# A four-layer network of attention, experts and convolution over 4096 tokens

A Trainium2 kernel in Tile, and a series of changes to it. Each change is traced through the code, then its result is given.

The residual stream stays in SBUF as eight tiles `x[b]` of 512 tokens each, and `layer0`, `layer1` and `late` add to it in turn. `late` runs 64 frames, eight per block; a typical frame issues the `scores`, `context`, `output`, `queries` and `values` of the attention, and hooks named "P", "V", "G" and "E" slip layer-3 steps of earlier blocks between them. TensorE fills PSUM tiles of the tags "two", "one", "c" and "o"; ScalarE and VectorE drain them, GpSimd takes some SBUF arithmetic, and DMAs move gates and results. Under `tc.manual_schedule()` the instructions go out as the code writes them. Tile adds the semaphores and gives a tile its slot at its first write, once the previous holder's accesses are done.

## The inputs

The reference program's inputs, by name, type and shape:

~~~text
L0_attn_x: float32 [8, 512, 128]
L0_attn_Wq: float32 [128, 128]
L0_attn_gq: float32 [128]
L0_attn_bq: float32 [128]
L0_attn_Wk: float32 [128, 128]
L0_attn_gk: float32 [128]
L0_attn_bk: float32 [128]
L0_attn_Wv: float32 [128, 128]
L0_attn_gv: float32 [128]
L0_attn_bv: float32 [128]
L0_attn_Wp: float32 [128, 128]
L0_attn_bp: float32 [128]
L0_ffn_Wm: float32 [128, 128]
L0_ffn_bm: float32 [128]
L0_ffn_expert_emb: float32 [16, 16]
L0_ffn_W1: float32 [16, 16, 64]
L0_ffn_b1: float32 [16, 64]
L0_ffn_W2: float32 [16, 64, 16]
L0_ffn_b2: float32 [16, 16]
L0_ffn_Wo: float32 [128, 128]
L0_ffn_bo: float32 [128]
L1_attn_w_qkv: float32 [384, 128]
L1_attn_w_out: float32 [128, 128]
L1_ffn_index_b: int32 [256]
L1_ffn_index_t: int32 [256]
L1_ffn_sw1: float32 [64, 128]
L1_ffn_sb1: float32 [64]
L1_ffn_sw2: float32 [64, 128]
L1_ffn_sb2: float32 [64]
L1_ffn_sw3: float32 [128, 64]
L1_ffn_sb3: float32 [128]
L1_ffn_s_ln_g: float32 [64]
L1_ffn_s_ln_b: float32 [64]
L1_ffn_sg_w: float32 [1, 128]
L1_ffn_sg_b: float32 [1]
L1_ffn_eg_w: float32 [8, 128]
L1_ffn_eg_b: float32 [8]
L1_ffn_exp_bias: float32 [8]
L1_ffn_ew1: float32 [8, 64, 128]
L1_ffn_eb1: float32 [8, 64]
L1_ffn_ew2: float32 [8, 64, 128]
L1_ffn_eb2: float32 [8, 64]
L1_ffn_ew3: float32 [8, 128, 64]
L1_ffn_eb3: float32 [8, 128]
L1_ffn_sel_ln_g: float32 [64]
L1_ffn_sel_ln_b: float32 [64]
L2_attn_q_w: float32 [16, 64, 128]
L2_attn_q_b: float32 [16, 1, 64]
L2_attn_k_w: float32 [16, 64, 128]
L2_attn_k_b: float32 [16, 1, 64]
L2_attn_v_w: float32 [16, 64, 128]
L2_attn_v_b: float32 [16, 1, 64]
L2_attn_l_w: float32 [128, 1024]
L2_attn_l_b: float32 [1, 128]
L2_ffn_expert_weights: float32 [1024, 2]
L2_ffn_expert_indices: int32 [1024, 2]
L2_ffn_w1_A: float32 [512, 128]
L2_ffn_w1_B: float32 [512, 512]
L2_ffn_w2_A: float32 [512, 512]
L2_ffn_w2_B: float32 [512, 128]
L3_attn_W1: float32 [128, 128]
L3_attn_W2: float32 [128, 128]
L3_attn_bias: float32 [128]
L3_attn_embeddings_table: float32 [21, 128]
L3_ffn_w_gate: float32 [352, 128]
L3_ffn_w_up: float32 [352, 128]
L3_ffn_w_down: float32 [128, 352]
~~~

## The kernel

This version passes the check below. Parts that the changes do not touch are left out, as marked.

~~~python
from types import SimpleNamespace
from contextlib import ExitStack, contextmanager
import numpy as np
import concourse.bacc as bacc
import concourse.bass as bass
import concourse.tile as tile
from concourse import mybir
from concourse.bass_utils import run_bass_kernel_spmd
F32 = mybir.dt.float32
I32 = mybir.dt.int32
U32 = mybir.dt.uint32
AF = mybir.ActivationFunctionType
ALU = mybir.AluOpType
AX = mybir.AxisListType
P = 128
D = 128
NB = 8
TB = 512
J = TB // P
NT = NB * J
EPS = 1e-5
def _constants():
# ... lines 23 to 41 left out
def _layout(w):
# ... lines 43 to 53 left out
    blobs["f0"] = {
        "wm": w["L0_ffn_Wm"],
        "bm": w["L0_ffn_bm"][:, None],
        "emb": np.tile(w["L0_ffn_expert_emb"], (8, 1)),
        "w1": np.tile(w["L0_ffn_W1"].transpose(1, 0, 2).reshape(16, 1024), (8, 1)),
        "b1": np.tile(w["L0_ffn_b1"].T, (2, 1)),
        "w2": np.tile(w["L0_ffn_W2"].transpose(1, 0, 2).reshape(64, 256), (2, 1)),
        "b2": np.tile(w["L0_ffn_b2"].T, (8, 1)),
# ... lines 62 to 129 left out
def body(ctx, tc, dram, spans, x_in, ib, it, ic, ei, out):
    nc = tc.nc
    const = ctx.enter_context(tc.tile_pool(name="const", bufs=1))
    resid = ctx.enter_context(tc.tile_pool(name="resid", bufs=1))
    stat = ctx.enter_context(tc.tile_pool(name="stat", bufs=3))
    norm = ctx.enter_context(tc.tile_pool(name="norm", bufs=2))
    banks = {}
    @contextmanager
    def psum(tags):
        with tc.tile_pool(
            name="psum", bufs=1, space=bass.MemoryType.PSUM, reuse_waits="tile"
        ) as pool:
            banks.update(pool=pool, tags=tags)
            yield
    def bank2():
        return banks["pool"].tile([P, 2, TB], F32, tag="two", name="ps2", bufs=banks["tags"]["two"])
    def bank3():
        return banks["pool"].tile([P, 3, TB], F32, tag="three", name="ps3", bufs=banks["tags"]["three"])
    def bank(tag="one"):
        if tag == "one" and "own" in banks:
            return banks["own"]
        return banks["pool"].tile([P, TB], F32, tag=tag, name="ps1", bufs=banks["tags"][tag])
    early = ExitStack()
    first = early.enter_context(tc.tile_pool(name="first", bufs=1))
    def load(blob, engine, pool=const):
        rows, cols = dram[blob].shape
        t = pool.tile([rows, cols], F32, tag=f"blob_{blob}", name=f"blob_{blob}")
        engine.dma_start(t, dram[blob])
        return {k: t[:, lo:hi] for k, (lo, hi) in spans[blob].items()}
    x = [resid.tile([P, J, D], F32, tag=f"x{b}", name=f"x{b}") for b in range(NB)]
# ... lines 160 to 166 left out
    bc_t = const.tile([P, n_bc], F32, tag="blob_bc", name="blob_bc")
# ... lines 168 to 171 left out
    idx_bc = first.tile([P, 2, 256], I32, tag="idx_bc", name="idx_bc")
    idx_col = first.tile([P, 2, 2], I32, tag="idx_col", name="idx_col")
# ... lines 174 to 176 left out
    exp_i = first.tile([P, 8, 2], I32, tag="exp_i", name="exp_i")
# ... lines 178 to 182 left out
    ones = const.tile([1, P], F32, tag="ones", name="ones")
    nc.vector.memset(ones, 1.0)
    half = const.tile([P, 64], F32, tag="half", name="half")
# ... lines 186 to 196 left out
    def mm(out_, lhs, rhs, start=True, stop=True):
        nc.tensor.matmul(out_, lhs, rhs, start=start, stop=stop)
    def by_token(terms, bias, width=D, tiles=J):
# ... lines 200 to 208 left out
        return pv
    def add_to_residual(b, pv):
        nc.vector.tensor_tensor(x[b], x[b], pv, ALU.add)
    def cols(t, j):
        return t[:, j * P : (j + 1) * P]
    def layer0():
        with ExitStack() as st:
            once = st.enter_context(tc.tile_pool(name="f0c", bufs=1))
            w1 = once.tile([P, 16, 2, 64], F32, tag="w1", name="w1")
            w2 = once.tile([P, 16, 2, 16], F32, tag="w2", name="w2")
            emb = once.tile([P, 8, 16], F32, tag="emb", name="emb")
            emb_f = emb.rearrange("p h e -> p (h e)")
            h = once.tile([P, NB, TB], F32, tag="h", name="h")
            acc = once.tile([P, NB, TB], F32, tag="acc", name="acc")
            depth = once.tile([P, NB, TB], F32, tag="depth", name="depth")
            gates = [tc.dram_tile([P, TB], F32, name=f"gates{b}") for b in range(NB)]
            G = J * 8
# ... lines 226 to 229 left out
            def over(v):
                return v.unsqueeze(2).to_broadcast(wide)
            def by_expert(v, b):
                return v[:, b, :].rearrange("p (g e) -> p g e", e=16)
            def small(tag):
                return once.tile([P, G], F32, tag=tag, name=tag)
            def big(tag):
                return once.tile(wide, F32, tag=tag, name=tag)
            def expand():
# ... lines 239 to 258 left out
                )
            def stats(b):
                l0[b]["by"] = stats_of(x[b], J)
            def scale(b):
                l0[b]["xn"] = xn = norm.tile([P, J, D], F32, tag="xn", name="xn")
# ... lines 264 to 271 left out
            def turned(b):
# ... lines 273 to 275 left out
                l0[b]["xt"] = norm.tile([P, TB], F32, tag="xt", name="xt")
# ... lines 277 to 283 left out
            def batch_norm():
                bmv = hp.tile([P, 3, 2], F32, tag="bmv", name="bmv")
                r3, sc, bi, ms = (
                    hp.tile([P, 3], F32, tag=tag, name=tag) for tag in ("r3", "sc", "bi", "ms")
# ... lines 288 to 303 left out
            def turn_v(b):
# ... lines 305 to 307 left out
                l0[b]["vt"] = ap.tile([P, TB], F32, tag="vt", name="vt")
                nc.vector.tensor_copy(l0[b]["vt"], ps)
            def gram(b):
# ... lines 311 to 314 left out
                l0[b]["vv"] = ap.tile([P, P], F32, tag="vv", name="vv")
# ... lines 316 to 318 left out
            def gram_out(b):
                ps = bank()
                mm(ps[:, :P], l0[b]["vv"], a0["wp"])
                l0[b]["m"] = ap.tile([P, P], F32, tag="m", name="m")
# ... lines 323 to 330 left out
            def logits(b):
# ... lines 332 to 335 left out
                mx = stat.tile([P, G], F32, tag="mx", name="mx")
# ... lines 337 to 383 left out
            with (
                tc.tile_pool(name="a0h", bufs=1) as hp,
                tc.tile_pool(name="a0", bufs=2) as ap,
                psum({"one": 8}),
                tc.manual_schedule(),
            ):
                hs = [hp.tile([P, NB, TB], F32, tag=f"h{k}", name=f"h{k}") for k in range(3)]
                bst = [hp.tile([P, NB, 6], F32, tag=f"bst{k}", name=f"bst{k}") for k in range(3)]
# ... lines 392 to 431 left out
            wp = st.enter_context(tc.tile_pool(name="f0", bufs=2))
            def spread(b, k):
                gs = wp.tile([P, 4, TB], F32, tag="gs", name="gs", bufs=3)
# ... lines 435 to 441 left out
            def first_half(b, e):
                hm = wp.tile([P, 4, TB], F32, tag="hm", name="hm", bufs=3)
# ... lines 444 to 455 left out
            def second_half(b, e, hm, gs):
# ... lines 457 to 463 left out
                pr = acc[:, b, :] if e == 0 else wp.tile([P, TB], F32, tag="pr", name="pr")
# ... lines 465 to 476 left out
            def places():
                for name, src, n, dst in (("fb", idx_bc, 256, at_row), ("fc", idx_col, 2, at_col)):
                    f = once.tile([P, 2, n], F32, tag=name, name=name)
                    neg = once.tile([P, n], F32, tag=name + "n", name=name + "n")
# ... lines 481 to 490 left out
                hit = once.tile([P, 256], F32, tag="fbn", name="hit")
# ... lines 492 to 513 left out
            with tc.manual_schedule():
# ... lines 515 to 531 left out
                def fetch(done):
                    k = len(gs)
                    if k < 4 * NB and k // 4 in written and (k < 3 or 4 * (k - 2) <= done):
                        gs[k] = spread(k // 4, k % 4)
# ... lines 536 to 547 left out
                for n in range(len(units) + 2):
                    first(n)
                    banks["own"] = threes[(n + 1) % 2][:, 0, :]
                    b, e = units[min(n, len(units) - 1)]
                    if e == 4 and b > 0:
                        finish(b - 1)
                    else:
                        side("P", n)
                    banks.pop("own")
# ... lines 557 to 562 left out
    at_row = first.tile([P, 256], F32, tag="at_row", name="at_row")
    rest = first.tile([P, NT], F32, tag="rest", name="rest")
    at_col = const.tile([P, 2], F32, tag="at_col", name="at_col")
    at_int = first.tile([P, 2], U32, tag="at_int", name="at_int")
    by_rows = tc.dram_tile([NT * P, D], F32, name="by_rows")
    inv = const.tile([P, NT], F32, tag="inv", name="inv")
    val = const.tile([P, 2, D], F32, tag="val", name="val")
    def stats_of(src, n):
        s6 = stat.tile([P, J, 6], F32, tag="s6", name="s6")
        mv = stat.tile([P, J, 2], F32, tag="mv", name="mv")
        rs = stat.tile([P, J], F32, tag="rs", name="rs")
        nb = stat.tile([P, J], F32, tag="nb", name="nb")
        for j in range(n):
            nc.vector.bn_stats(s6[:, j, :], src[:, j, :])
        for j in range(n):
            nc.vector.bn_aggr(mv[:, j, :], s6[:, j, :])
        nc.vector.tensor_scalar(nb[:, :n], mv[:, :n, 0], -1.0, None, ALU.mult)
        rstd_(rs[:, :n], mv[:, :n, 1])
        nc.gpsimd.tensor_tensor(nb[:, :n], nb[:, :n], rs[:, :n], ALU.mult)
        return nb, rs
    def scaled(dst, src, by, n, j0=0):
# ... lines 584 to 592 left out
    t = [{} for _ in range(NB)]
    def stats(b):
        t[b]["by"] = stats_of(x[b], J)
    def scale(b, part=(0, J)):
        if part[0] == 0:
            t[b]["xn"] = norm.tile([P, J, D], F32, tag="xn", name="xn")
        scaled(t[b]["xn"], x[b], t[b]["by"], part[1], part[0])
    def turned(pool, tag, src, bufs=2):
# ... lines 601 to 603 left out
        dst = pool.tile([P, TB], F32, tag=tag, name=tag, bufs=bufs)
        nc.scalar.copy(dst, ps)
        return dst
    def turn_(b):
        t[b]["xt"] = turned(norm, "xt", t[b]["xn"])
# ... lines 609 to 619 left out
    def put_rows(b, pool, engine, tag=None):
        put = pool.tile([P, 4 if tag else 2, TB], F32, tag=tag or "put", name="put")
        for m in range(2):
            engine.tensor_scalar(
                put[:, m, :], c["iota512"], float(b * TB), at_col[:, m : m + 1], ALU.add, ALU.is_equal
            )
        return put
    def keep_clock(n):
        ps = bank()
        for _ in range(n):
            mm(cols(ps, 0), ident, ident)
    def put_product(put):
        return by_token([(lambda j, m=m: cols(put[:, m, :], j), val[:, m, :]) for m in range(2)], None)
    def scaled_add(b, pv, by):
        for j in range(J):
            t = b * J + j
            nc.vector.scalar_tensor_tensor(
                x[b][:, j, :], pv[:, j, :], by[:, t : t + 1], x[b][:, j, :], ALU.mult, ALU.add
            )
    def layer1():
        with tc.tile_pool(name="l1", bufs=2) as wp, tc.tile_pool(name="l1c", bufs=1) as once:
            zts = [once.tile([65, TB], F32, tag=f"zt{i}", name="zt") for i in range(3)]
            def exponential(tag, src, shape):
                ex = wp.tile(shape, F32, tag=f"ex{tag}", name="ex")
                re = wp.tile(shape, F32, tag=f"re{tag}", name="re")
# ... lines 645 to 651 left out
            def q_map(b):
                ex, re = t[b]["eq"]
                t[b]["q"] = wp.tile([P, TB], F32, tag="q", name="q")
                nc.gpsimd.tensor_scalar(ex, ex, 1.0, None, ALU.min)
                nc.gpsimd.tensor_tensor(t[b]["q"], ex, re, ALU.add)
            def project_kv(b):
# ... lines 658 to 662 left out
                t[b]["v"] = v = wp.tile([P, J, P + 1], F32, tag="v", name="v")
                nc.scalar.copy(v[:, :, :P], pkv[:, :, P:])
            def k_map(b):
                ex, re = t[b]["ek"]
                t[b]["k"] = wp.tile([P, J, P], F32, tag="k", name="k")
                nc.vector.scalar_tensor_tensor(t[b]["k"], ex, 1.0, re, ALU.min, ALU.add)
                nc.gpsimd.memset(t[b]["v"][:, :, P : P + 1], 1.0)
            def gather(b):
# ... lines 671 to 679 left out
                t[b]["kv"] = kv = wp.tile([P, P + 16], F32, tag="kv", name="kv")
                kc = wp.tile([P, 1], F32, tag="kc", name="kc")
# ... lines 682 to 684 left out
            def attend(b):
# ... lines 686 to 695 left out
                dn = wp.tile([P, 2, 2, 16], F32, tag="dn", name="dn")
                nc.vector.tensor_scalar(dn, pv[:, :, :, P:], 1e-6, None, ALU.add)
                nc.vector.reciprocal(dn, dn)
                t[b]["o"] = o = wp.tile([P, J, P], F32, tag="o", name="o")
# ... lines 700 to 706 left out
            def turn_o(b):
# ... lines 708 to 710 left out
                t[b]["ot"] = wp.tile([P, TB], F32, tag="ot", name="ot")
                nc.scalar.copy(t[b]["ot"], ps)
            def output(b):
                ot = t[b]["ot"]
                add_to_residual(b, by_token([(lambda j: cols(ot, j), l1["wout"])], None))
            def f_stats(b):
                t[b]["fby"] = stats_of(x[b], J)
            def f_scale(b):
                t[b]["fxn"] = wp.tile([P, J, D], F32, tag="fxn", name="fxn")
# ... lines 720 to 725 left out
            def gated(z, pv, n):
                s = wp.tile([P, J, 64], F32, tag="s", name="s")
                nc.scalar.activation(s[:, :n, :], pv[:, :, :64], AF.Tanh, scale=0.5)
                def rest_of_it():
                    nc.vector.scalar_tensor_tensor(
                        s[:, :n, :], s[:, :n, :], 1.0, pv[:, :, :64], ALU.add, ALU.mult
                    )
                    nc.vector.scalar_tensor_tensor(
                        z, s[:, :n, :], 0.5, pv[:, :, 64:], ALU.mult, ALU.mult
                    )
                return rest_of_it
            def f_product(b):
                fxt = t[b]["fxt"]
                pv = by_token([(lambda j: cols(fxt, j), l1["sw12"])], bc["sb12"][0:1, :])
                t[b]["z"] = wp.tile([P, J, 64], F32, tag="z", name="z", bufs=4)
# ... lines 741 to 744 left out
            def z_stats(b):
                t[b]["zby"] = stats_of(t[b]["z"], J)
            def z_scale(b):
                t[b]["zn"] = wp.tile([P, J, 64], F32, tag="zn", name="zn")
                scaled(t[b]["zn"], t[b]["z"], t[b]["zby"], J)
# ... lines 750 to 760 left out
            def z_turn(b):
                z_turned(t[b]["zn"], b % 2, J)
# ... lines 763 to 766 left out
            def z_out_by_three(b):
                zt = zts[b % 2]
                pv = by_token([(lambda j: cols(zt, j), l1["sw3"][:65])], None)
                zo = wp.tile([P, J, D], F32, tag="zo", name="zo", bufs=1)
# ... lines 771 to 782 left out
            def chosen_rows():
                for m in range(2):
                    c_["row", m] = row = once.tile([P, D], F32, tag=f"row{m}", name="row")
# ... lines 786 to 788 left out
            def chosen_products():
                xm = once.tile([P, 256], F32, tag="xm", name="xm")
# ... lines 791 to 804 left out
                c_["sc"] = sc = once.tile([P, 2, 9], F32, tag="sc9", name="sc9")
                nc.scalar.activation(sc, g9, AF.Tanh, scale=0.5)
                for m in range(2):
# ... lines 808 to 810 left out
                    s = once.tile([P, TB], F32, tag=f"se{m}", name="se")
                    nc.scalar.activation(s, two[:, 0, :], AF.Tanh, scale=0.5)
                    c_["s", m] = s
                c_["zs"] = once.tile([P, 4, 64], F32, tag="zs", name="zs")
                pz = by_token([(lambda j: cols(xm, j), l1["sw12"])], bc["sb12"][0:1, :], tiles=2)
                c_["gated"] = gated(c_["zs"][:, 2:, :], pz, 2)
            def chosen_gates():
                sc = c_["sc"]
                wide = [P, 2, 8]
                biased = once.tile(wide, F32, tag="biased", name="biased")
                c_["one"] = one = once.tile(wide, F32, tag="one", name="one")
                sel = once.tile(wide, F32, tag="sel", name="sel")
                at_f = once.tile([P, 2], F32, tag="at_f", name="at_f")
                score = once.tile([P, 2], F32, tag="score", name="score")
# ... lines 825 to 827 left out
                for m in range(2):
                    top = wp.tile([P, 8], F32, tag="top", name="top")
                    at = wp.tile([P, 8], U32, tag="at", name="at")
# ... lines 831 to 855 left out
            def chosen_mix():
                score = c_["score"]
                mix = once.tile([P, 2, 2], F32, tag="mix", name="mix")
# ... lines 859 to 861 left out
                c_["pick"] = pick = once.tile([P, 2, 8], F32, tag="pick", name="pick")
# ... lines 863 to 868 left out
                c_["pickt"] = pickt = once.tile([8, 256], F32, tag="pickt", name="pickt")
                nc.scalar.copy(pickt, pp[:8, :256])
            def chosen_scale():
                c_["zn"] = zn = once.tile([P, 4, 64], F32, tag="znc", name="znc")
# ... lines 873 to 882 left out
            def chosen_turn():
# ... lines 884 to 886 left out
                for m in range(2):
                    ze = wp.tile([P, 8, 64], F32, tag="ze", name="ze")
# ... lines 889 to 898 left out
                    zte = wp.tile([P, TB], F32, tag="zte", name="zte")
                    nc.scalar.copy(zte, pt)
                    pts.append(zte)
            def chosen_out():
# ... lines 903 to 909 left out
                for m in range(2):
                    pom = po[:, m * D : (m + 1) * D]
                    for i in range(4):
                        mm(
                            pom,
                            cols(pts[m], i),
                            cols(l1["ew3"], i),
                            start=(m == 0 and i == 0),
                            stop=False,
                        )
# ... lines 920 to 926 left out
                nc.vector.tensor_tensor(
                    val, val, po[:, : 2 * D].rearrange("p (m d) -> p m d", m=2), ALU.add
                )
            def chosen_put():
                scaled_add(0, put_product(c_["put"]), inv)
            stages = (
                (f_stats, -3),
# ... lines 934 to 937 left out
                (project_q, 0),
                (stats, 2),
                (attend, -1),
                (f_scale, -3),
# ... lines 942 to 953 left out
            with tc.manual_schedule():
                nc.scalar.activation(
                    stat.tile([P, J], F32, tag="nb", name="nb")[:, :1], half[:, :1], AF.Exp
                )
                for zt in zts:
                    nc.gpsimd.memset(zt[64:65, :], 1.0)
                for i in range(NB):
                    for f, lag in stages:
                        if 0 <= i + lag < NB and (f, i) != (turn_, 0):
                            f(i + lag)
                gather(7)
# ... lines 965 to 1007 left out
                z_out_by_three(4)
                t[6]["gated"]()
                z_stats(6)
                f_product(7)
# ... lines 1012 to 1014 left out
                chosen_turn()
                t[7]["gated"]()
                z_scale(5)
                c_["put"] = put_rows(0, wp, nc.vector)
                z_turn(5)
                chosen_out()
                z_stats(7)
# ... lines 1022 to 1028 left out
                xn = norm.tile([P, J, D], F32, tag="xn", name="xn")
                scaled(xn, x[0], by, J)
                nc.gpsimd.tensor_tensor(
                    x[0], x[0], bc["lb"].unsqueeze(1).to_broadcast([P, J, D]), ALU.add
                )
                keep_clock(6)
                t[0]["next"] = turned(norm, "xt", xn)
                z_scale(7)
                z_turn(7)
# ... lines 1038 to 1048 left out
    def fp4_scale(pool, src, blocks, bufs=1):
        shape = [P, blocks, 16]
        s3 = src.rearrange("p (n k) -> p n k", k=16)
        sc = pool.tile([P, blocks], F32, tag=f"fsc{blocks}", name="fsc", bufs=bufs)
        rc = pool.tile([P, blocks], F32, tag=f"frc{blocks}", name="frc", bufs=bufs)
        a = pool.tile(shape, F32, tag=f"fa{blocks}", name="fa", bufs=bufs)
# ... lines 1055 to 1061 left out
    def fp4_round(pool, dst, sc, a, blocks):
        shape = [P, blocks, 16]
        m = pool.tile(shape, F32, tag=f"fm{blocks}", name="fm")
# ... lines 1065 to 1078 left out
    def late_weights(wp):
        for name in ("gate", "up", "down"):
            n = I3 if name == "down" else 3 * D
            wq = wp.tile([P, 3 * D], F32, tag="wq", name="wq_" + name, bufs=1)
# ... lines 1083 to 1089 left out
            if name == "down":
                for i, w in chunks:
                    nc.tensor.transpose(ps[:w, i * P : (i + 1) * P], wq[:, i * P : i * P + w], ident)
                wt["down"] = const.tile([P, 3, P], F32, tag="wd", name="wd")
# ... lines 1094 to 1097 left out
            else:
                for i, w in chunks:
                    nc.tensor.transpose(ps[:, i * P : i * P + w], cols(wq, i)[:w], ident[:w, :w])
                wt[name] = const.tile([P, I3], F32, tag="wt_" + name, name="wt_" + name)
                nc.vector.tensor_copy(wt[name], ps[:, :I3])
            yield "V"
        ef = wp.tile([P, 8, 2], F32, tag="ef", name="ef", bufs=1)
        nc.vector.tensor_copy(ef, exp_i)
        ew = l3w["ew"].rearrange("p (t k) -> p t k", t=8)
        gk = wp.tile([P, 8, 2, 8], F32, tag="gk", name="gk", bufs=1)
# ... lines 1108 to 1114 left out
        gate = wp.tile([P, 8, 8], F32, tag="gate", name="gate", bufs=1)
# ... lines 1116 to 1120 left out
        gt = norm.tile([P, J, D], F32, tag="xn", name="gt")[:64, 0, :]
# ... lines 1122 to 1127 left out
    def late():
        with tc.tile_pool(name="a2", bufs=2) as wp, tc.tile_pool(name="l3", bufs=1) as lp:
            N = NB * 8
            qb = wp.tile([P, 8], F32, tag="qb", name="qb", bufs=1)
            xts, vs_, qks, exs, outs = {}, {}, {}, {}, {}
            steps = {}
            def at(frame, hook, *fs):
                steps.setdefault((frame, hook), []).extend(fs)
            def hook(frame, kind):
                for f in steps.pop((frame, kind), ()):
                    f()
            def norm_steps(b, dst, bias=None, part=(0, J)):
# ... lines 1140 to 1142 left out
                def stats():
                    s6 = stat.tile([P, J, 6], F32, tag="s6", name="s6")
                    t["mv"] = mv = stat.tile([P, J, 2], F32, tag="mv", name="mv")
                    t["rs"] = rs = stat.tile([P, J], F32, tag="rs", name="rs")
# ... lines 1147 to 1150 left out
                    t["nb"] = nb = stat.tile([P, J], F32, tag="nb", name="nb")
# ... lines 1152 to 1154 left out
                def scale():
                    rs, nb = t["rs"], t["nb"]
                    t["xn"] = xn = norm.tile([P, J, D], F32, tag="xn", name="xn")
# ... lines 1158 to 1172 left out
                def turn_():
# ... lines 1174 to 1176 left out
                    nc.scalar.copy(dst(), ps[:, part[0] * P : part[1] * P])
                return stats, scale, turn_, t
            def new_xt(b):
                def make():
                    xts[b] = wp.tile([P, TB], F32, tag="xt", name="xt")
                    return xts[b]
                return make
            def values(n):
                if n < N:
                    b, cc = divmod(n, 8)
                    ps = bank()
                    pv = ps.rearrange("p (j n) -> p j n", j=J)
                    for j in range(J):
                        mm(
                            pv[:, j, :],
                            cols(xts[b], j),
                            cols(a2["v"], cc),
                            start=(j == 0),
                            stop=(j == J - 1),
                        )
                    vs_[n] = v = wp.tile([P, J, P], F32, tag="v", name="v")
                    bias = cols(bc["vb"], cc).unsqueeze(1).to_broadcast([P, J, P])
                    nc.vector.tensor_tensor(v, pv, bias, ALU.add)
            def queries(n):
                if n < N:
                    b, cc = divmod(n, 8)
                    pq, pk = bank(), bank()
                    mm(pq, cols(a2["q"], cc), xts[b])
                    mm(pk, cols(a2["k"], cc), xts[b])
                    q = wp.tile([P, TB], F32, tag="q", name="q", bufs=3)
                    k = wp.tile([P, TB], F32, tag="k", name="k", bufs=3)
                    nc.scalar.activation(q, pq, AF.Identity, bias=qb[:, cc : cc + 1], scale=0.125)
                    nc.vector.tensor_scalar(k, pk, a2["kb"][:, cc : cc + 1], None, ALU.add)
                    qks[n] = q, k
            def scores(n, half, between):
                q, k = qks[n]
                if half == 0:
                    ex = {}
                    sm = wp.tile([P, J, 2], F32, tag="sm", name="sm")
                    vs = wp.tile([P, J, 2, 64], F32, tag="vs", name="vs")
                    exs[n] = ex, sm, vs
                ex, sm, vs = exs[n]
                tiles = (2 * half, 2 * half + 1)
                made = {}
                for kt in tiles:
                    ps = bank2()
                    for i in range(2):
                        r = slice(64 * i, 64 * (i + 1))
                        mm(ps[:, i, :], k[r, kt * P : (kt + 1) * P], q[r, :])
                    nm = wp.tile([P, 2], F32, tag="nm", name="nm", bufs=4)
                    nc.vector.tensor_reduce(nm, ps, AX.X, ALU.max, negate=True)
                    made[kt] = ps, nm
                for kt in tiles:
                    ps, nm = made[kt]
                    ex[kt] = wp.tile([P, 2, TB], F32, tag="ex", name="ex", bufs=7)
                    for i in range(2):
                        nc.scalar.activation(
                            ex[kt][:, i, :],
                            ps[:, i, :],
                            AF.Exp,
                            bias=nm[:, i : i + 1],
                            accum_out=sm[:, kt, i : i + 1],
                        )
                    if kt == tiles[0]:
                        between()
            def weigh(n, half):
                ex, sm, vs = exs[n]
                tiles = slice(2 * half, 2 * half + 2)
                nc.vector.reciprocal(sm[:, tiles, :], sm[:, tiles, :])
                nc.gpsimd.tensor_tensor(
                    vs[:, tiles, :, :],
                    vs_[n][:, tiles, :].rearrange("p j (i n) -> p j i n", i=2),
                    sm[:, tiles, :].unsqueeze(3).to_broadcast([P, 2, 2, 64]),
                    ALU.mult,
                )
            def context(n):
                ex, sm, vs = exs.pop(n)
                ps = bank("c")
                for kt in range(J):
                    for i in range(2):
                        mm(
                            ps[64 * i : 64 * (i + 1), :],
                            vs[:, kt, i, :],
                            ex[kt][:, i, :],
                            start=(kt == 0),
                            stop=(kt == J - 1),
                        )
                ct = wp.tile([P, TB], F32, tag="ct", name="ct")
                nc.scalar.copy(ct, ps)
                return ct
            def output(n, ct):
                b, cc = divmod(n, 8)
                if cc == 0:
                    outs[b] = bank("o")
                for j in range(J):
                    mm(
                        cols(outs[b], j),
                        cols(ct, j),
                        cols(a2["l"], cc),
                        start=(cc == 0 and j == 0),
                        stop=(cc == 7 and j == J - 1),
                    )
                if cc == 7 and n < N - 1:
                    add_to_residual(b, outs[b].rearrange("p (j d) -> p j d", j=J))
# ... lines 1281 to 1283 left out
            def fetch(b):
                ges[b] = lp.tile([P, 4, TB], F32, tag="ge", name="ge")
                for i in range(2):
                    nc.sync.dma_start(
                        ges[b][64 * i : 64 * (i + 1), :, :],
                        gates2.rearrange("(c i) b t -> i b c t", i=2)[i, b]
                        .unsqueeze(0)
                        .to_broadcast([64, 4, TB]),
                    )
            def experts(b, xt, meanwhile):
                cg = lp.tile([P, 4, TB], F32, tag="cg", name="cg")
                hms, pcs = {}, {}
                def low(cc):
                    pa = bank()
                    mm(pa, cols(f2["w1a"], cc), xt)
                    a = lp.tile([P, TB], F32, tag="lowa", name="lowa", bufs=2)
                    nc.vector.tensor_copy(a, pa)
                    return a
                def up(cc, a, fs):
                    for f in fs:
                        hms[cc, f] = wp.tile([P, 2, TB], F32, tag="ex", name="hm", bufs=7)
                        p1 = bank2()
                        for i in range(2):
                            r = slice(64 * i, 64 * (i + 1))
                            mm(p1[:, i, :], w1b[r, cc, f * P : (f + 1) * P], a[r, :])
                        nc.scalar.activation(hms[cc, f], p1, AF.Gelu)
                def down(cc, fs):
                    if fs[0] == 0:
                        pcs[cc] = bank("c")
                    for f in fs:
                        for i in range(2):
                            e = 2 * cc + i
                            mm(
                                pcs[cc][64 * i : 64 * (i + 1), :],
                                w2a[:, f, e * 64 : (e + 1) * 64],
                                hms[cc, f][:, i, :],
                                start=(f == 0),
                                stop=(f == 3),
                            )
                    if fs[-1] == 3:
                        nc.vector.tensor_tensor(cg[:, cc, :], pcs[cc], ges[b][:, cc, :], ALU.mult)
                a = low(0)
                for cc in range(5):
                    nxt = low(cc + 1) if cc < 3 else None
                    for fs in ((0, 1), (2, 3)):
                        if cc < 4:
                            up(cc, a, fs)
                        if cc == 0 and fs[0] == 0:
                            meanwhile()
                        if cc > 0:
                            down(cc - 1, fs)
                    a = nxt
                ps = bank()
                for j in range(J):
                    for i in range(4):
                        mm(
                            cols(ps, j),
                            cols(cg[:, i, :], j),
                            cols(f2["w2b"], i),
                            start=(j == 0 and i == 0),
                            stop=(j == J - 1 and i == 3),
                        )
                add_to_residual(b, ps.rearrange("p (j d) -> p j d", j=J))
                if b == 0:
                    fetch(1)
            pad = 20
            turned_taps = tuple(range(1, 13))
            tap_w = {}
            def tap_weights():
                w = lp.tile([P, 4, TB], F32, tag="cg", name="tapw")
# ... lines 1354 to 1358 left out
            def shared3(b):
                t = {}
                def xp():
                    if "xp" not in t:
                        t["xp"] = lp.tile([P, pad + TB], F32, tag="xp", name="xp", bufs=2)
                        nc.gpsimd.memset(t["xp"][:, :pad], 0.0)
                    return t["xp"]
                def tile_(name, make):
                    if name not in t:
                        t[name] = make()
                    return t[name]
                return xp, tile_
            def layer3(b, xp, tile_, part=(0, J), conv_bank="one", h_tag="h"):
# ... lines 1372 to 1377 left out
                def block(tag, bufs=1):
                    return lambda: lp.tile([P, TB], F32, tag=tag, name=tag, bufs=bufs)
                def tap(i):
                    return xp()[:, pad - i + lo : pad - i + hi], l3["taps"][:, i : i + 1]
                def conv_v(*taps):
                    acc = tile_("acc", block("acc", 2))[:, lo:hi]
                    for i in taps:
                        src, w = tap(i)
                        if "acc" in t:
                            nc.vector.scalar_tensor_tensor(acc, src, w, acc, ALU.mult, ALU.add)
                        else:
                            nc.vector.tensor_scalar(acc, src, w, None, ALU.mult)
                        t["acc"] = acc
                def conv_s(*taps):
                    for i in taps:
                        src, w = tap(i)
                        if "acs" not in t:
                            t["acs"] = p = tile_("acs", block("acs", 2))[:, lo:hi]
                            nc.scalar.activation(p, src, AF.Copy, scale=w)
                        else:
                            p = block("prod", 3)()[:, :n]
                            nc.scalar.activation(p, src, AF.Copy, scale=w)
                            nc.gpsimd.tensor_tensor(t["acs"], t["acs"], p, ALU.add)
# ... lines 1401 to 1420 left out
                def conv_out():
# ... lines 1422 to 1431 left out
                    added(t["conv"])
                def quant_x1():
                    src = t2["xn"][:, j0:j1, :].rearrange("p j d -> p (j d)")
                    t["fx"] = fp4_scale(lp, src, n // 16, 1 if whole else 2)
                def quant_x2():
                    t["xq"] = t["fx"][1].rearrange("p n k -> p (n k)")
                    fp4_round(lp, t["xq"], *t["fx"], n // 16)
                def turn_x():
                    ps = bank()
                    for j in range(j1 - j0):
# ... lines 1442 to 1444 left out
                def h_tile():
                    if h_tag == "h":
                        return lp.tile([P, J, I3], F32, tag="h", name="h")
                    wide = lp.tile([P, 4, TB], F32, tag=h_tag, name="h")
                    flat = wide.rearrange("p a t -> p (a t)")
                    return flat[:, : J * I3].rearrange("p (j i) -> p j i", j=J)
                def gated(j):
                    h = tile_("h", h_tile)
                    if whole:
                        pg, pu = bank(), bank()
                    else:
                        two = bank2()
                        pg, pu = two[:, 0, :], two[:, 1, :]
                    mm(pg[:, :I3], cols(t["xt"], j - j0), wt["gate"])
                    mm(pu[:, :I3], cols(t["xt"], j - j0), wt["up"])
                    s = lp.tile([P, I3], F32, tag="s", name="s", bufs=2)
                    nc.scalar.activation(s, pg[:, :I3], AF.Tanh, scale=0.5)
                    def rest():
                        nc.vector.scalar_tensor_tensor(s, s, 1.0, pg[:, :I3], ALU.add, ALU.mult)
                        nc.vector.scalar_tensor_tensor(
                            h[:, j, :], s, 0.5, pu[:, :I3], ALU.mult, ALU.mult
                        )
                    t["rest", j] = rest
                def gated_v(j):
                    t.pop(("rest", j))()
                def pair(i):
                    h = tile_("h", h_tile)
                    return h[:, 2 * i : 2 * i + 2, :].rearrange("p j i -> p (j i)")
                def quant_h1(i):
                    t["fh", i] = fp4_scale(lp, pair(i), 44)
                def quant_h2(i):
                    fp4_round(lp, pair(i), *t["fh", i], 44)
                def quant_h2_tile(i, j):
# ... lines 1478 to 1481 left out
                def turn_h(i):
                    h = tile_("h", h_tile)
                    ht = tile_("ht", lambda: lp.tile([P, J, 3, P], F32, tag="ht", name="ht"))
                    for j in (2 * i, 2 * i + 1):
                        pt = bank()
                        for k, w in chunks:
                            nc.tensor.transpose(
                                pt[:w, k * P : (k + 1) * P], h[:, j, k * P : k * P + w], ident
                            )
                        nc.scalar.copy(
                            ht[:, j, :2, :], pt[:, : 2 * P].rearrange("p (i n) -> p i n", i=2)
                        )
                        nc.scalar.copy(ht[:96, j, 2, :], pt[:96, 2 * P : 3 * P])
                def down():
                    ht = tile_("ht", None)
                    po = bank()
                    for j in range(j0, j1):
                        for k, w in chunks:
                            mm(
                                cols(po, j),
                                ht[:w, j, k, :],
                                wt["down"][:w, k, :],
                                start=(j == j0 and k == 0),
                                stop=(j == j1 - 1 and k == 2),
                            )
                    added(po)
                    nc.sync.dma_start(
                        out[b * TB + lo : b * TB + hi, :].rearrange("(j p) d -> p j d", p=P),
                        x[b][:, j0:j1, :],
                    )
                stats, scale, turn_, _ = norm_steps(
                    b, lambda: xp()[:, pad + lo : pad + hi], "b3", part
                )
                stats2, scale2, _, t2 = norm_steps(b, None, None, part)
                return SimpleNamespace(**{k: v for k, v in locals().items() if callable(v)})
            def planned(b, f0_):
                s = layer3(b, *shared3(b))
                late_x = 7 if b == NB - 2 else 8
                plan = [
                    (1, "V", s.stats),
                    (1, "G", s.scale),
                    (1, "E", s.turn_),
                    (2, "V", lambda: s.conv_v(1, 2, 3, 4)),
                    (2, "G", lambda: s.conv_s(6, 7)),
                    (2, "E", lambda: s.conv_s(8, 9, 10)),
                    (3, "V", lambda: s.conv_v(5)),
                    (3, "G", lambda: s.conv_s(11, 12)),
                    (3, "E", lambda: s.conv_s(13, 14, 15)),
                    (4, "G", lambda: s.conv_s(16, 17)),
                    (4, "E", lambda: s.conv_s(18, 19, 20)),
                    (5, "V", s.join),
                    (5, "E", s.conv_out),
                    (6, "V", s.stats2),
                    (6, "G", s.scale2),
                    (7, "V", s.quant_x1),
                    (late_x, "V", s.quant_x2),
                    (late_x, "E", s.turn_x),
                    (11, "V", lambda: s.quant_h1(0)),
                    (12, "V", lambda: s.quant_h2(0)),
                    (13, "V", lambda: s.quant_h1(1)),
                    (14, "V", lambda: s.quant_h2(1)),
                    (14, "P", lambda: s.turn_h(0)),
                    (15, "P", lambda: s.turn_h(1)),
                    (15, "E", s.down),
                ]
                for j in range(J):
                    plan.append((9 + j, "P", lambda j=j: s.gated(j)))
                    plan.append((9 + j, "V", lambda j=j: s.gated_v(j)))
                for frame, kind, f in plan:
                    at(f0_ + frame, kind, f)
                return s
            for b in range(1, NB):
                stats, scale, turn_, _ = norm_steps(b, new_xt(b), "lb")
                n = max(8 * b - 9, 3)
                at(n, "V", stats)
                at(n + 1, "G", scale)
                at(n + 1, "E", turn_)
            start = [8 * b + (9 if b < 2 else 8) for b in range(NB)]
            experts_after = {}
            for b in range(2):
                made = {}
                def make(made=made):
                    made["xt"] = lp.tile([P, TB], F32, tag="xt3", name="xt3", bufs=2)
                    return made["xt"]
                stats, scale, turn_, _ = norm_steps(b, make)
                at(8 * b + 9, "V", stats)
                at(8 * b + 9, "G", scale)
                at(8 * b + 9, "E", turn_)
                experts_after[8 * b + 9] = (b, made)
            for b in range(NB - 1):
                last = planned(b, start[b])
            weights = []
            at(24, "G", lambda: weights.extend(tap_weights()))
            for k in range(len(turned_taps)):
                at(25 + k, "G", lambda: weights.pop(0)())
            def end():
                xp, tile_ = shared3(NB - 1)
                A, B = (
                    layer3(NB - 1, xp, tile_, (2 * i, 2 * i + 2), "co"[i], "ge") for i in range(2)
                )
                L = last
# ... lines 1583 to 1630 left out
                L.quant_h2(1)
                A.quant_h1(0)
                B.gated(2)
                B.gated(3)
                B.gated_v(2)
                A.quant_h2(0)
                L.turn_h(1)
                B.gated_v(3)
                L.down()
                B.quant_h1(1)
                A.turn_h(0)
                B.quant_h2_tile(1, 0)
                B.quant_h2_tile(1, 1)
                A.down()
                B.turn_h(1)
                B.down()
            def rows_in(b):
                made = {}
                def make():
                    made["put"] = put_rows(b, lp, nc.vector, "cg")
                def product():
                    scaled_add(b, put_product(made["put"]), inv)
                return make, product
            for b in range(1, NB):
                make, product = rows_in(b)
                at(b - 1, "V", make)
                at(b - 1, "E", product)
            with tc.manual_schedule():
                nc.vector.tensor_scalar(qb, a2["qb"], 0.125, None, ALU.mult)
                fetch(0)
                xts[0] = t[0]["next"]
                queries(0)
                for n in range(N):
                    scores(n, 0, lambda: (n > 0 or (values(0), queries(1)), hook(n, "P")))
                    hook(n, "V")
                    if n - 1 in exs:
                        ct = context(n - 1)
                    weigh(n, 0)
                    hook(n, "G")
                    scores(n, 1, lambda: queries(n + 2))
# ... lines 1671 to 1675 left out
                    if n in experts_after:
                        eb, made = experts_after[n]
                        kept = []
                        experts(eb, made["xt"], lambda: kept.append(context(n)))
                        ct = kept[0]
                end()
            assert not steps, steps
    with tc.manual_schedule():
        layer0()
        later = ctx.enter_context(tc.tile_pool(name="later", bufs=1, side="right"))
        f2.update(load("f2", nc.sync, later))
        a2.update(load("a2", nc.sync, later))
        with psum({"two": 2, "one": 4}):
            layer1()
# ... lines 1690 to 1692 left out
def build(inputs):
    w = {k: np.asarray(v) for k, v in inputs.items()}
    arrays, spans = _joined(_layout(w))
    arrays["x"] = np.ascontiguousarray(w["L0_attn_x"].reshape(NT * P, D))
    arrays["ib"] = np.ascontiguousarray(w["L1_ffn_index_b"].reshape(1, 256))
    arrays["it"] = np.ascontiguousarray(w["L1_ffn_index_t"].reshape(1, 256))
# ... lines 1699 to 1704 left out
    dram = {
        k: nc.dram_tensor(f"in_{k}", a.shape, mybir.dt.from_np(a.dtype), kind="ExternalInput").ap()
        for k, a in arrays.items()
    }
    out = nc.dram_tensor("out", (NT * P, D), F32, kind="ExternalOutput").ap()
# ... lines 1710 to 1717 left out
~~~

## The check

Each version is built for the chip and then run in the instruction-level simulator with its race detector on. The run must end, and the outputs must be finite and agree with the reference within bounds. A version can fail by a data race (a PSUM bank conflict among them), a semaphore race, a deadlock, NaN or inf, wrong values, a read of memory that it has not written, or a refusal by the build. The simulator fills memory that was never written with NaN and refuses most reads of bytes that still belong to an earlier tile. Tile gives a tile its slot at its first write; tiles of one tag take their slots in the order in which the code first writes them, while other ready work may be reordered; a deadlock over slots is found when the kernel is built.

## Change 1, to the kernel above

~~~diff
--- before.py
+++ after.py
@@ -1184,7 +1184,7 @@
             def values(n):
                 if n < N:
                     b, cc = divmod(n, 8)
-                    ps = bank()
+                    ps = bank("c")
                     pv = ps.rearrange("p (j n) -> p j n", j=J)
                     for j in range(J):
                         mm(
~~~

The PSUM tile that `values` fills is now taken from tag "c" instead of tag "one". Two things are to be checked: whether, in the 64 frames, each "c" tile is fully read before the next is first written, across `context`, `values` and the `pcs` tiles of `experts`, and whether the `values(0)` and `values(n + 1)` calls always find a "c" slot that earlier-issued instructions release.

A `[P, TB]` fp32 tile fills one 2 KiB bank, and the Trainium skill ("PSUM — Partial Sum Buffer") gives eight. `scores` keeps two `bank2` tiles live, `queries` two "one" tiles and `outs[b]` one "o" tile, so "c" has one slot. `context` issues `nc.scalar.copy(ct, ps)` itself, and `values` issues its own addition into `v`. `pcs[cc]` opens in `down(cc, (0, 1))` and is read in `down(cc, (2, 3))`, with only an `up` on "two" between; `meanwhile()` runs `context(n)` before the first `down`. In the 64 frames, each "c" tile's reader is therefore issued before the next tile's first write.

`values(0)` runs inside `scores(0, 0, ...)`, before any `context`. `values(n + 1)` follows `output(n - 1, ct)`; the tile before it is that of `values(0)`, of `context(n - 1)` or, in frames 10 and 18, `pcs[3]`. Its reader is already issued and waits for nothing that is issued later, so the slot comes free. `start=(j == 0)` clears the whole bank's written-bits, and the other three slices overwrite disjoint columns.

Verdict: it passes the check.

Result: the version passed the check.

## Change 2, to the kernel above

~~~diff
--- before.py
+++ after.py
@@ -1184,7 +1184,7 @@
             def values(n):
                 if n < N:
                     b, cc = divmod(n, 8)
-                    ps = bank()
+                    ps = bank("c")
                     pv = ps.rearrange("p (j n) -> p j n", j=J)
                     for j in range(J):
                         mm(
@@ -1200,9 +1200,9 @@
             def queries(n):
                 if n < N:
                     b, cc = divmod(n, 8)
-                    pq, pk = bank(), bank()
+                    pk, pq = bank(), bank()
+                    mm(pk, cols(a2["k"], cc), xts[b])
                     mm(pq, cols(a2["q"], cc), xts[b])
-                    mm(pk, cols(a2["k"], cc), xts[b])
                     q = wp.tile([P, TB], F32, tag="q", name="q", bufs=3)
                     k = wp.tile([P, TB], F32, tag="k", name="k", bufs=3)
                     nc.scalar.activation(q, pq, AF.Identity, bias=qb[:, cc : cc + 1], scale=0.125)
@@ -1333,19 +1333,21 @@
                         if cc > 0:
                             down(cc - 1, fs)
                     a = nxt
-                ps = bank()
-                for j in range(J):
-                    for i in range(4):
-                        mm(
-                            cols(ps, j),
-                            cols(cg[:, i, :], j),
-                            cols(f2["w2b"], i),
-                            start=(j == 0 and i == 0),
-                            stop=(j == J - 1 and i == 3),
-                        )
-                add_to_residual(b, ps.rearrange("p (j d) -> p j d", j=J))
                 if b == 0:
                     fetch(1)
+                def last():
+                    ps = bank()
+                    for j in range(J):
+                        for i in range(4):
+                            mm(
+                                cols(ps, j),
+                                cols(cg[:, i, :], j),
+                                cols(f2["w2b"], i),
+                                start=(j == 0 and i == 0),
+                                stop=(j == J - 1 and i == 3),
+                            )
+                    add_to_residual(b, ps.rearrange("p (j d) -> p j d", j=J))
+                return last
             pad = 20
             turned_taps = tuple(range(1, 13))
             tap_w = {}
@@ -1516,43 +1518,44 @@
                 return SimpleNamespace(**{k: v for k, v in locals().items() if callable(v)})
             def planned(b, f0_):
                 s = layer3(b, *shared3(b))
-                late_x = 7 if b == NB - 2 else 8
+                soon = b < 2 or b == NB - 2
+                z = 9 - soon
                 plan = [
-                    (1, "V", s.stats),
+                    (1, "V", s.stats) if b < 2 else (0, "E", s.stats),
                     (1, "G", s.scale),
                     (1, "E", s.turn_),
                     (2, "V", lambda: s.conv_v(1, 2, 3, 4)),
                     (2, "G", lambda: s.conv_s(6, 7)),
                     (2, "E", lambda: s.conv_s(8, 9, 10)),
-                    (3, "V", lambda: s.conv_v(5)),
+                    (2, "E", lambda: s.conv_v(5)),
                     (3, "G", lambda: s.conv_s(11, 12)),
                     (3, "E", lambda: s.conv_s(13, 14, 15)),
                     (4, "G", lambda: s.conv_s(16, 17)),
                     (4, "E", lambda: s.conv_s(18, 19, 20)),
                     (5, "V", s.join),
                     (5, "E", s.conv_out),
-                    (6, "V", s.stats2),
+                    (5, "E", s.stats2),
                     (6, "G", s.scale2),
-                    (7, "V", s.quant_x1),
-                    (late_x, "V", s.quant_x2),
-                    (late_x, "E", s.turn_x),
-                    (11, "V", lambda: s.quant_h1(0)),
-                    (12, "V", lambda: s.quant_h2(0)),
-                    (13, "V", lambda: s.quant_h1(1)),
-                    (14, "V", lambda: s.quant_h2(1)),
-                    (14, "P", lambda: s.turn_h(0)),
-                    (15, "P", lambda: s.turn_h(1)),
-                    (15, "E", s.down),
+                    (6, "E", s.quant_x1) if soon else (7, "V", s.quant_x1),
+                    (z - 1, "V", s.quant_x2),
+                    (z - 1, "E", s.turn_x),
+                    (z + 2, "V", lambda: s.quant_h1(0)),
+                    (z + 3, "V", lambda: s.quant_h2(0)),
+                    (z + 4, "V", lambda: s.quant_h1(1)),
+                    (z + 5, "V", lambda: s.quant_h2(1)),
+                    (z + 5, "P", lambda: s.turn_h(0)),
+                    (z + 6, "P", lambda: s.turn_h(1)),
+                    (z + 6, "E", s.down),
                 ]
                 for j in range(J):
-                    plan.append((9 + j, "P", lambda j=j: s.gated(j)))
-                    plan.append((9 + j, "V", lambda j=j: s.gated_v(j)))
+                    plan.append((z + j, "P", lambda j=j: s.gated(j)))
+                    plan.append((z + j, "V", lambda j=j: s.gated_v(j)))
                 for frame, kind, f in plan:
                     at(f0_ + frame, kind, f)
                 return s
             for b in range(1, NB):
                 stats, scale, turn_, _ = norm_steps(b, new_xt(b), "lb")
-                n = max(8 * b - 9, 3)
+                n = max(8 * b - 10, 3)
                 at(n, "V", stats)
                 at(n + 1, "G", scale)
                 at(n + 1, "E", turn_)
@@ -1662,12 +1665,15 @@
                 queries(0)
                 for n in range(N):
                     scores(n, 0, lambda: (n > 0 or (values(0), queries(1)), hook(n, "P")))
+                    if n - 1 in experts_after:
+                        waiting()
                     hook(n, "V")
                     if n - 1 in exs:
                         ct = context(n - 1)
                     weigh(n, 0)
                     hook(n, "G")
-                    scores(n, 1, lambda: queries(n + 2))
+                    scores(n, 1, lambda: None)
+                    queries(n + 2)
                     if n > 0:
                         output(n - 1, ct)
                     values(n + 1)
@@ -1676,7 +1682,7 @@
                     if n in experts_after:
                         eb, made = experts_after[n]
                         kept = []
-                        experts(eb, made["xt"], lambda: kept.append(context(n)))
+                        waiting = experts(eb, made["xt"], lambda: kept.append(context(n)))
                         ct = kept[0]
                 end()
             assert not steps, steps
~~~

`values` moves to tag "c", `queries` is reordered and issued later, layer-3 steps shift frames, and the final product of `experts` becomes `last`, run through `waiting()` one frame later. Two things are to be checked: whether `last` can obtain its "one" bank where `waiting()` stands between `s.gated` and `s.gated_v`, and whether `s.stats` reads `x[b]` only after every addition it needs.

`soon` holds for block 0, so `z` is 8, and `start[0]` is 9: `s.gated(j)` stands in hook "P" of frames 17 to 20 and `s.gated_v(j)` in hook "V" of the same frame. `experts_after` holds 9 and 17, so `waiting()` runs in frames 10 and 18. Of the eight PSUM banks, two live `bank2` tiles in `scores` take four and "c" and "o" one each, which leaves "one" two slots.

In frame 18, `pg, pu = bank(), bank()` of `s.gated(1)` takes both. `waiting()` then needs a third for `ps = bank()` in `last`. The slots are freed by `rest()`, issued in `hook(18, "V")`. On VectorE's in-order queue it stands behind the `add_to_residual` of `last`, which waits for the matmuls of `last`, which wait for a slot. The circle is closed. Frame 10 has no `s.gated` in its hook "P", so frame 18 is the first to meet it.

`s.stats` is in order: for `b < 2` it sits in hook "V" of frame 8b + 10, after `waiting()`; otherwise in hook "E" of frame 8b + 8, past `output(n - 1, ct)`.

Verdict: it deadlocks.

Result: the version deadlocked.

~~~text
DeadlockException: Deadlock detected!
Tile ps1_7392 (needed by I-7393, InstMatmult from kernel.py::198) is waiting for a slot of tag 'one' of pool 'psum' (bufs=2); all of that tag's slots are held by ps1_7383, ps1_7384.
If the tiles on a line above must be live at the same time, raise bufs= for their tag or give some of them another tag.
  line 1720, in kernel: nc, arrays = build(inputs)
  line 1716, in build: with tile.TileContext(nc) as tc, ExitStack() as ctx:
~~~

## Change 3, on top of change 1

~~~diff
--- before.py
+++ after.py
@@ -1200,9 +1200,9 @@
             def queries(n):
                 if n < N:
                     b, cc = divmod(n, 8)
-                    pq, pk = bank(), bank()
+                    pk, pq = bank(), bank()
+                    mm(pk, cols(a2["k"], cc), xts[b])
                     mm(pq, cols(a2["q"], cc), xts[b])
-                    mm(pk, cols(a2["k"], cc), xts[b])
                     q = wp.tile([P, TB], F32, tag="q", name="q", bufs=3)
                     k = wp.tile([P, TB], F32, tag="k", name="k", bufs=3)
                     nc.scalar.activation(q, pq, AF.Identity, bias=qb[:, cc : cc + 1], scale=0.125)
@@ -1333,19 +1333,21 @@
                         if cc > 0:
                             down(cc - 1, fs)
                     a = nxt
-                ps = bank()
-                for j in range(J):
-                    for i in range(4):
-                        mm(
-                            cols(ps, j),
-                            cols(cg[:, i, :], j),
-                            cols(f2["w2b"], i),
-                            start=(j == 0 and i == 0),
-                            stop=(j == J - 1 and i == 3),
-                        )
-                add_to_residual(b, ps.rearrange("p (j d) -> p j d", j=J))
                 if b == 0:
                     fetch(1)
+                def last():
+                    ps = bank("c")
+                    for j in range(J):
+                        for i in range(4):
+                            mm(
+                                cols(ps, j),
+                                cols(cg[:, i, :], j),
+                                cols(f2["w2b"], i),
+                                start=(j == 0 and i == 0),
+                                stop=(j == J - 1 and i == 3),
+                            )
+                    add_to_residual(b, ps.rearrange("p (j d) -> p j d", j=J))
+                return last
             pad = 20
             turned_taps = tuple(range(1, 13))
             tap_w = {}
@@ -1516,43 +1518,44 @@
                 return SimpleNamespace(**{k: v for k, v in locals().items() if callable(v)})
             def planned(b, f0_):
                 s = layer3(b, *shared3(b))
-                late_x = 7 if b == NB - 2 else 8
+                soon = b < 2 or b == NB - 2
+                z = 9 - soon
                 plan = [
-                    (1, "V", s.stats),
+                    (1, "V", s.stats) if b < 2 else (0, "E", s.stats),
                     (1, "G", s.scale),
                     (1, "E", s.turn_),
                     (2, "V", lambda: s.conv_v(1, 2, 3, 4)),
                     (2, "G", lambda: s.conv_s(6, 7)),
                     (2, "E", lambda: s.conv_s(8, 9, 10)),
-                    (3, "V", lambda: s.conv_v(5)),
+                    (2, "E", lambda: s.conv_v(5)),
                     (3, "G", lambda: s.conv_s(11, 12)),
                     (3, "E", lambda: s.conv_s(13, 14, 15)),
                     (4, "G", lambda: s.conv_s(16, 17)),
                     (4, "E", lambda: s.conv_s(18, 19, 20)),
                     (5, "V", s.join),
                     (5, "E", s.conv_out),
-                    (6, "V", s.stats2),
+                    (5, "E", s.stats2),
                     (6, "G", s.scale2),
-                    (7, "V", s.quant_x1),
-                    (late_x, "V", s.quant_x2),
-                    (late_x, "E", s.turn_x),
-                    (11, "V", lambda: s.quant_h1(0)),
-                    (12, "V", lambda: s.quant_h2(0)),
-                    (13, "V", lambda: s.quant_h1(1)),
-                    (14, "V", lambda: s.quant_h2(1)),
-                    (14, "P", lambda: s.turn_h(0)),
-                    (15, "P", lambda: s.turn_h(1)),
-                    (15, "E", s.down),
+                    (6, "E", s.quant_x1) if soon else (7, "V", s.quant_x1),
+                    (z - 1, "V", s.quant_x2),
+                    (z - 1, "E", s.turn_x),
+                    (z + 2, "V", lambda: s.quant_h1(0)),
+                    (z + 3, "V", lambda: s.quant_h2(0)),
+                    (z + 4, "V", lambda: s.quant_h1(1)),
+                    (z + 5, "V", lambda: s.quant_h2(1)),
+                    (z + 5, "P", lambda: s.turn_h(0)),
+                    (z + 6, "P", lambda: s.turn_h(1)),
+                    (z + 6, "E", s.down),
                 ]
                 for j in range(J):
-                    plan.append((9 + j, "P", lambda j=j: s.gated(j)))
-                    plan.append((9 + j, "V", lambda j=j: s.gated_v(j)))
+                    plan.append((z + j, "P", lambda j=j: s.gated(j)))
+                    plan.append((z + j, "V", lambda j=j: s.gated_v(j)))
                 for frame, kind, f in plan:
                     at(f0_ + frame, kind, f)
                 return s
             for b in range(1, NB):
                 stats, scale, turn_, _ = norm_steps(b, new_xt(b), "lb")
-                n = max(8 * b - 9, 3)
+                n = max(8 * b - 10, 3)
                 at(n, "V", stats)
                 at(n + 1, "G", scale)
                 at(n + 1, "E", turn_)
@@ -1662,12 +1665,15 @@
                 queries(0)
                 for n in range(N):
                     scores(n, 0, lambda: (n > 0 or (values(0), queries(1)), hook(n, "P")))
+                    if n - 1 in experts_after:
+                        waiting()
                     hook(n, "V")
                     if n - 1 in exs:
                         ct = context(n - 1)
                     weigh(n, 0)
                     hook(n, "G")
-                    scores(n, 1, lambda: queries(n + 2))
+                    scores(n, 1, lambda: None)
+                    queries(n + 2)
                     if n > 0:
                         output(n - 1, ct)
                     values(n + 1)
@@ -1676,7 +1682,7 @@
                     if n in experts_after:
                         eb, made = experts_after[n]
                         kept = []
-                        experts(eb, made["xt"], lambda: kept.append(context(n)))
+                        waiting = experts(eb, made["xt"], lambda: kept.append(context(n)))
                         ct = kept[0]
                 end()
             assert not steps, steps
~~~

The final product of `experts` becomes `last`, run through `waiting()` in the next frame on a "c" bank, while `queries` is reordered and issued later and layer-3 steps shift frames. Two things are to be checked: whether `last` finds the "c" slot released by instructions issued before it, and whether `s.stats` at its new hooks reads `x[b]` only after every addition it needs.

`waiting()` runs in frames 10 and 18. One frame earlier, `experts` issued `context(n)` with `nc.scalar.copy(ct, ps)`, then `pcs[0]` to `pcs[3]`, each closed by the multiply into `cg[:, cc, :]`. `exs.pop(n)` makes frames 10 and 18 skip `context(n - 1)`, and `scores` uses "two" while `s.gated` uses "one". The single "c" slot is thus released by instructions already issued, and `add_to_residual` inside `last` drains it before `values(n + 1)`. `last` also reads `cg`: frame 10 precedes the next "cg" tile of frame 17, and frame 18 precedes `tapw` in frame 24.

From block 1 on, `x[b]` gains chosen rows in frame b - 1; blocks 0 to 6 gain attention through `output` in frame 8b + 8 and, for `b < 2`, the sum in `last`. For `b < 2` the statistics are in hook "V" of frame 8b + 10, issued after `waiting()`. For blocks 2 to 6 they are in hook "E" of frame 8b + 8. The loop's only unprinted lines follow `values(n + 1)`, and `assert not steps, steps` requires that hook to run, so it comes after `output(n - 1, ct)`.

Verdict: it passes the check.

Result: the version passed the check.
